# A change to a kernel

A Trainium2 kernel in raw Bass for eight cores. Each change is traced through the code before it is run; then its result is given, and at the end why.

## The inputs

From the reference program:

~~~python
kernel_name = 'mk_recurrent_d1_jaxref_1024_8ab2b6'
def setup_inputs(seed: int = 0):
    np.random.seed(seed)
    _w = jnp.asarray
    def _L0_attn_setup():
        import jax, jax.numpy as jnp
        import numpy as np
        D_MODEL = 1024
        NUM_HEADS = 16
        D_K = D_MODEL // NUM_HEADS
        ROPE_THETA = 10000.0
        def _apply_rope(t):
            S, dk = (t.shape[-2], t.shape[-1])
            inv_freq = 1.0 / ROPE_THETA ** (jnp.arange(0, dk, 2) / dk)
            angles = jnp.outer(jnp.arange(S), inv_freq)
            cos = jnp.repeat(jnp.cos(angles), 2, axis=-1).astype(t.dtype)
            sin = jnp.repeat(jnp.sin(angles), 2, axis=-1).astype(t.dtype)
            t_even = t[..., 0::2]
            t_odd = t[..., 1::2]
            t_rot = jnp.stack([-t_odd, t_even], axis=-1).reshape(t.shape)
            return t * cos + t_rot * sin
        key = jax.random.key(seed)
        kx, kq, kk, kv, ko = jax.random.split(key, 5)
        B, S = (4, 2048)
        std = (2.0 / (D_MODEL + D_MODEL)) ** 0.5
        def w(k):
            return jax.random.truncated_normal(k, -3.0, 3.0, (D_MODEL, D_MODEL), jnp.float32) * std
        return {'x': jax.random.normal(kx, (B, S, D_MODEL), jnp.float32), 'Wq': w(kq), 'Wk': w(kk), 'Wv': w(kv), 'Wo': w(ko)}
    _L0_attn_in = _L0_attn_setup()
    def _L0_ffn_setup():
        import jax, jax.numpy as jnp
        import numpy as np
        B, S, H, F, G = (8, 2048, 1024, 4096, 128)
        EPS = 1e-05
        def _dequant(q, scales, g):
            K, N = q.shape
            w = (q.astype(jnp.float32) - 128.0).reshape(K // g, g, N) * scales[:, None, :]
            return w.reshape(K, N)
        key = jax.random.key(seed)
        ks = jax.random.split(key, 8)
        x = jax.random.normal(ks[0], (B, S, H), dtype=jnp.float32)
        ln_gamma = jnp.ones((H,), jnp.float32)
        ln_beta = jnp.zeros((H,), jnp.float32)
        fc1_q = jax.random.randint(ks[1], (H, F), 0, 256, dtype=jnp.int32)
        fc2_q = jax.random.randint(ks[2], (F, H), 0, 256, dtype=jnp.int32)
        fc1_scales = jax.random.uniform(ks[3], (H // G, F), jnp.float32) * 0.02 + 0.001
        fc2_scales = jax.random.uniform(ks[4], (F // G, H), jnp.float32) * 0.02 + 0.001
        fc1_bias = jax.random.normal(ks[5], (F,), jnp.float32) * 0.02
        fc2_bias = jax.random.normal(ks[6], (H,), jnp.float32) * 0.02
        return {'x': x, 'ln_gamma': ln_gamma, 'ln_beta': ln_beta, 'fc1_q': fc1_q, 'fc1_scales': fc1_scales, 'fc1_bias': fc1_bias, 'fc2_q': fc2_q, 'fc2_scales': fc2_scales, 'fc2_bias': fc2_bias}
    _L0_ffn_in = _L0_ffn_setup()
    _d = {
        "L0_attn_x": _L0_attn_in["x"],
        "L0_attn_Wq": _L0_attn_in["Wq"],
        "L0_attn_Wk": _L0_attn_in["Wk"],
        "L0_attn_Wv": _L0_attn_in["Wv"],
        "L0_attn_Wo": _L0_attn_in["Wo"],
        "L0_ffn_ln_gamma": _L0_ffn_in["ln_gamma"],
        "L0_ffn_ln_beta": _L0_ffn_in["ln_beta"],
        "L0_ffn_fc1_q": _L0_ffn_in["fc1_q"],
        "L0_ffn_fc1_scales": _L0_ffn_in["fc1_scales"],
        "L0_ffn_fc1_bias": _L0_ffn_in["fc1_bias"],
        "L0_ffn_fc2_q": _L0_ffn_in["fc2_q"],
        "L0_ffn_fc2_scales": _L0_ffn_in["fc2_scales"],
        "L0_ffn_fc2_bias": _L0_ffn_in["fc2_bias"],
    }
    _x0 = _d["L0_attn_x"]
    _d["L0_attn_x"] = jax.random.normal(jax.random.fold_in(jax.random.key(seed), 1), (8, 2048, 1024), dtype=_x0.dtype)
    del _x0
    return _d
~~~

## The kernel

This version passes the check below. Parts that the changes do not touch are left out, as marked.

~~~python
import numpy as np
from contextlib import ExitStack
import concourse.bass as bass
import concourse.mybir as mybir
from concourse.bass_utils import run_bass_kernel_spmd
F32 = mybir.dt.float32
BF16 = mybir.dt.bfloat16
I32 = mybir.dt.int32
AF = mybir.ActivationFunctionType
ALU = mybir.AluOpType
AX = mybir.AxisListType
S = 2048
D = 1024
H = 16
DK = 64
F = 4096
NT = S // 128
NCH = D // 128
NFC = F // 128
NP = H // 2
EPS = 1e-5
LN8 = float(np.log(0.125))
BASE = 16896
TOP = 229344
def fap(t, dims, offset=0):
    return bass.AP(t, offset, [[t.shape[1], 128]] + [list(d) for d in dims])
LEAD = 40.0
LAST_FILL = 147
N_ATT = 48
class Waits:
    def __init__(self, e):
        self.e = e
        self.past = {}
    def wait_ge(self, sem, value):
        if self.past.get(sem.num, 0) < value:
            self.past[sem.num] = value
            self.e.wait_ge(sem, value)
    def at(self, ins, sem, value):
        if self.past.get(sem.num, 0) < value:
            self.past[sem.num] = value
            ins._wait_ge(sem, value)
        return ins
class Plan:
    def __init__(self):
        self.steps = [(m, qg, c) for m in range(NP) for qg in range(4) for c in range(2 * qg + 2)]
        self.front_late()
        self.make_order()
        self.make_steps()
    def front_late(self):
        late = []
        self.front = []
# ... lines 52 to 75 left out
        at = 0.0
        for what, m, part in blocks:
# ... lines 78 to 91 left out
        at = 0.0
# ... lines 93 to 102 left out
    def weight(self, m, qg, c):
        w = 1.8 if c == 2 * qg + 1 else 3.0 if c == 2 * qg else 3.2
        w += 5.5 if c == 0 else 0.5 if c == 1 else 0.0
        return 1.15 * w if m == 0 else w
    def make_steps(self):
        ns = len(self.steps)
        self.fill = {s: [] for s in range(-1, ns)}
        self.due = {s: [] for s in range(ns + 8)}
        self.dq = {}
        self.use = {}
# ... lines 113 to 124 left out
        def begin(key, b):
            self.bank[key] = b
            self.prior[key] = newest[b]
        def end(key, s):
            self.use[key] = len(self.use)
            self.step_of[key] = s
            newest[self.bank[key]] = self.use[key]
        def place(piece, s):
# ... lines 133 to 136 left out
            if piece[0] in "qv":
# ... lines 138 to 149 left out
                self.sq_read[(m, j, tg)] = sq_use
                if m == NP - 1:
                    if j == 1:
                        self.due[s + 3].append(("rope7", tg, 0))
                elif tg == 3:
                    sin = s + (4 if m == 5 else 5)
                    add = max(sin + 2, 20 * (m - 1))
                    self.due[sin].append(("sin", m, j))
                    self.due[sin + 1].append(("cos", m, j))
# ... lines 159 to 162 left out
            if piece[0] == "norm7" or (piece[0] == "norm" and piece != ("norm", 0, 1)):
                sq_use = self.use[piece]
        def fill_to(target, s):
            nonlocal filled
            while pieces and filled + 0.5 * pieces[0][0] <= target:
                cost, piece = pieces.pop(0)
                filled += cost
                place(piece, s)
        fill_to(LEAD, -1)
        done = 0
# ... lines 173 to 187 left out
def build_nc():
    nc = bass.Bass("TRN2", target_bir_lowering=False)
    nc.sbuf_base = TOP
    x_d = nc.dram_tensor("x", [S, D], F32, kind="ExternalInput")
    wq_d = nc.dram_tensor("wq", [NP * 128, D], F32, kind="ExternalInput")
    wk_d = nc.dram_tensor("wk", [NP * 128, D], F32, kind="ExternalInput")
    wv_d = nc.dram_tensor("wv", [D, D], F32, kind="ExternalInput")
    wo_d = nc.dram_tensor("wo", [D, D], F32, kind="ExternalInput")
    gam_d = nc.dram_tensor("ln_gamma", [128, NCH], F32, kind="ExternalInput")
    bet_d = nc.dram_tensor("ln_beta", [128, NCH], F32, kind="ExternalInput")
    q1_d = nc.dram_tensor("fc1_q", [NFC * 128, D], I32, kind="ExternalInput")
    s1_d = nc.dram_tensor("fc1_scales", [NFC, D], F32, kind="ExternalInput")
    b1_d = nc.dram_tensor("fc1_bias", [128, NFC], F32, kind="ExternalInput")
    q2_d = nc.dram_tensor("fc2_q", [F, D], I32, kind="ExternalInput")
    s2_d = nc.dram_tensor("fc2_scales", [NFC, D], F32, kind="ExternalInput")
    b2_d = nc.dram_tensor("fc2_bias", [D], F32, kind="ExternalInput")
    ang_d = nc.dram_tensor("angles", [96, S], F32, kind="ExternalInput")
    idn_d = nc.dram_tensor("ident", [128, 128], F32, kind="ExternalInput")
    msk_d = nc.dram_tensor("cmask", [128, 128], F32, kind="ExternalInput")
    out_d = nc.dram_tensor("out", [S, D], F32, kind="ExternalOutput")
    y_d = nc.dram_tensor("y_spill", [8 * 128, NFC * 256], BF16, kind="Internal")
    w1_d = nc.dram_tensor("w1_deq", [NFC * 128, D], BF16, kind="Internal")
    w2_d = nc.dram_tensor("w2_deq", [F, D], BF16, kind="Internal")
    g2_d = nc.dram_tensor("g2_row", [16, 128], F32, kind="Internal")
    def at(name, cols, dt, off):
        return nc.alloc_sbuf_tensor_at(name, [128, cols], dt, offset=off).ap().tensor
    pos = [BASE]
    def const(name, cols, dt, size):
        off = pos[0]
        pos[0] += (cols * size + 31) // 32 * 32
        return at(name, cols, dt, off)
# ... lines 219 to 244 left out
    def region(size):
        off = pos[0]
        pos[0] += size
        assert pos[0] <= TOP, pos[0]
        return off
    RA, RB, RC = region(32768), region(32768), region(32768)
    RD = region(16384)
    RE = region(20480)
    RF = region(12288)
    RG = region(18432)
    RH = region(8192)
    RI = region(8192)
    RK = region(20480)
# ... lines 258 to 260 left out
    qb = [[at(f"qk{i}{j}", S, BF16, RD + 8192 * i + 4096 * j) for j in range(2)] for i in range(2)]
    raw = [at(f"raw{j}", S, BF16, RE + 4096 * j) for j in range(2)]
    swp = [at(f"swp{j}", S, BF16, RE + 8192 + 4096 * j) for j in range(2)]
    sq = at("sq", S, BF16, RE + 16384)
    pbuf = [at(f"pb{i}", 1024, BF16, RF + 2048 * i) for i in range(6)]
    linv = [at(f"linv{i}", 512, F32, RG + 2048 * i) for i in range(2)]
    wqk = [[at(f"wqk{i}{j}", 1024, BF16, RH + 4096 * i + 2048 * j) for j in range(2)] for i in range(2)]
    cos_t = at("cos_t", S, BF16, RI)
    sin_t = at("sin_t", S, BF16, RI + 4096)
# ... lines 270 to 278 left out
    ang = at("ang_sb", S, F32, RG)
    wave = at("wave_sb", S, BF16, RG + 8192)
# ... lines 281 to 290 left out
    plan = Plan()
    steps = plan.steps
    ns = len(steps)
    n_kt = 2 * ns
    def use(*key):
        return plan.use[key] + 1
    n_use = len(plan.use)
    def last_v(p):
        return use("v", p, 7)
    def bound_no(m, tg=0):
        return m if m < NP - 1 else NP - 1 + tg
    def dq_set(k):
        return k % 3 if k < N_ATT else k % 2
    def dq_loaded(k):
        return 32 * (k // 3 + 1 if k < N_ATT else N_ATT // 3 + 1 + (k - N_ATT) // 2)
    n_jobs = 2 * NFC
    with ExitStack() as es:
        def sem(name):
            return es.enter_context(nc.semaphore(name))
        def sems(name, n):
            return [sem(f"{name}{i}") for i in range(n)]
        ps = [es.enter_context(nc.psum_tensor(f"ps{i}", [128, 1024], F32)) for i in range(4)]
        fb = [ps[3][:, 0:512], ps[3][:, 512:1024]]
        ring = [ps[i][:, 512 * j:512 * (j + 1)] for i in (0, 1) for j in (0, 1)]
        d_x, d_idn, d_msk, d_const, d_ang, d_wave = sems("d_x", 8), sem("d_idn"), sem("d_msk"), sem("d_const"), sem("d_ang"), sem("d_wave")
        d_wqk, d_wv, d_swp, d_swp0, d_swp7 = sems("d_wqk", 2), sems("d_wv", 4), sems("d_swp", 2), sems("d_swp0", 4), sems("d_swp7", 4)
        d_dqin, d_dqout, d_g2row, d_g2rep = sems("d_dqin", 3), sems("d_dqout", 3), sem("d_g2row"), sem("d_g2rep")
        d_w1, d_w2, d_wo, d_yout, d_y = sems("d_w1", 4), sem("d_w2"), sem("d_wo"), sems("d_yout", 3), sems("d_y", 3)
        d_xt, d_out = sems("d_xt", 2), sems("d_out", 2)
        s_set = sem("s_set")
        s_bn, s_ag, s_lnv, s_r1, s_nb, s_xnb, s_T, s_xn = (sem(n) for n in ("s_bn", "s_ag", "s_lnv", "s_r1", "s_nb", "s_xnb", "s_T", "s_xn"))
        s_sin, s_qk0, s_raw0, s_v0, s_v0out, s_sq0, s_cos0, s_rope0 = (sem(n) for n in ("s_sin", "s_qk0", "s_raw0", "s_v0", "s_v0out", "s_sq0", "s_cos0", "s_rope0"))
        s_use, s_evac, s_sq, s_cos, s_rope, s_sq7, s_cos7, s_rope7 = (sem(n) for n in ("s_use", "s_evac", "s_sq", "s_cos", "s_rope", "s_sq7", "s_cos7", "s_rope7"))
        s_run, s_bprod, s_bln, s_bexp, s_stb, s_g2p, s_g2e = (sem(n) for n in ("s_run", "s_bprod", "s_bln", "s_bexp", "s_stb", "s_g2p", "s_g2e"))
        s_sc, s_exp, s_mask, s_val, s_lns, s_li, s_o = (sem(n) for n in ("s_sc", "s_exp", "s_mask", "s_val", "s_lns", "s_li", "s_o"))
        s_dq, s_hg, s_h, s_fc1, s_silu = (sem(n) for n in ("s_dq", "s_hg", "s_h", "s_fc1", "s_silu"))
        s_op, s_fc2, s_res, s_z, s_gate, s_gs, s_fin = (sem(n) for n in ("s_op", "s_fc2", "s_res", "s_z", "s_gate", "s_gs", "s_fin"))
        def sync_prog(e):
            w = Waits(e)
            def load_x(t):
                if t >= 5:
                    w.wait_ge(s_xnb, t - 4)
                e.dma_start(out=xbuf[t % 8][:], in_=x_d[128 * t:128 * (t + 1), :]).then_inc(d_x[t % 8], 16)
            def dq_load(k):
# ... lines 335 to 337 left out
                if k < 3:
                    w.wait_ge(s_xnb, NT)
                    w.wait_ge(s_T, NT)
                    w.wait_ge(d_wave, 128)
                elif k < N_ATT:
                    w.wait_ge(s_dq, k - 2)
                else:
# ... lines 345 to 347 left out
            def dq_store(k):
                wt, c = divmod(k, NFC)
                w.wait_ge(s_dq, k + 1)
                e.dma_start(out=(w1_d, w2_d)[wt][128 * c:128 * (c + 1), :], in_=dqo[dq_set(k)][:]).then_inc(d_dqout[dq_set(k)], 16)
            def load_w1(f):
                w.wait_ge(*((s_use, use("q", NP - 1, 1, 3)) if f < 4 else (s_fc1, 4 * (f - 3))))
                if f < 3:
                    for k in (NFC - 1, NFC - 2, NFC - 3):
                        w.wait_ge(d_dqout[dq_set(k)], 16 * (k // 3 + 1))
                e.dma_start(out=w1t[f % 4][:], in_=w1_d[128 * f:128 * (f + 1), :]).then_inc(d_w1[f % 4], 16)
            def wait_stored():
                for k in (N_ATT - 1, N_ATT - 2, N_ATT - 3):
                    w.wait_ge(d_dqout[dq_set(k)], 16 * (k // 3 + 1))
            def load_y(g):
                if g == 0:
                    w.wait_ge(s_dq, n_jobs)
                    w.wait_ge(d_yout[(NFC - 4) % 3], 16 * ((NFC - 4) // 3 + 1))
                    e.dma_start(out=ybuf[0][:, 0:256 * (NFC - 3)], in_=y_d[0:128, 0:256 * (NFC - 3)]).then_inc(d_y[0], 16)
                    return
                w.wait_ge(*((s_fc1, 4 * NFC) if g < 3 else (s_fc2, 4 * (g - 2))))
                for f in (NFC - 1, NFC - 2, NFC - 3):
                    w.wait_ge(d_yout[f % 3], 16 * (f // 3 + 1))
                e.dma_start(out=ybuf[g % 3][:], in_=y_d[128 * g:128 * (g + 1), :]).then_inc(d_y[g % 3], 16)
            def load_xt(t):
                if t >= 2:
                    w.wait_ge(s_fin, 2 * t - 2)
                w.wait_ge(s_h, NCH)
                w.wait_ge(s_rope7, 4)
                e.dma_start(out=xt[t % 2][:], in_=x_d[128 * t:128 * (t + 1), :]).then_inc(d_xt[t % 2], 16)
            for t in range(5):
                load_x(t)
            e.dma_start(out=ang[0:96, :], in_=ang_d[:]).then_inc(d_ang, 16)
            for t in range(1, NT):
                if t + 4 < NT:
                    load_x(t + 4)
# ... lines 383 to 386 left out
            for s in range(ns):
# ... lines 388 to 395 left out
                if ("g2",) in plan.fill[s]:
                    w.wait_ge(s_evac, use("g2"))
                    e.dma_start(out=g2_d[:], in_=g2b[0:16, :]).then_inc(d_g2row, 16)
                if s == ns - 4:
# ... lines 400 to 433 left out
        def gpsimd_prog(e):
# ... lines 435 to 444 left out
            e.memset(hsel[64:128, 1:2], 1.0).then_inc(s_set, 1)
            def load_wqk(m):
                e.dma_start(out=wqk[m % 2][0][:], in_=wq_d[128 * m:128 * (m + 1), :]).then_inc(d_wqk[m % 2], 16)
                e.dma_start(out=wqk[m % 2][1][:], in_=wk_d[128 * m:128 * (m + 1), :]).then_inc(d_wqk[m % 2], 16)
            def load_wv(p):
                e.dma_start(out=fap(wv[p], [[256, NCH], [1, 256]]),
                            in_=bass.AP(wv_d, 256 * p, [[D, 128], [128 * D, NCH], [1, 256]])).then_inc(d_wv[p], 16)
            def exchange(j, lo, hi, done):
                for a, b in ((0, 32), (32, 0), (64, 96), (96, 64)):
                    e.dma_start(out=swp[j][a:a + 32, lo:hi], in_=raw[j][b:b + 32, lo:hi]).then_inc(done, 16)
            def exchange0(j, tg):
                w.wait_ge(s_raw0, 2 * tg + j + 1)
                exchange(j, 512 * tg, 512 * (tg + 1), d_swp0[tg])
            load_wqk(0)
            load_wv(0)
            for t in range(NT + 3):
# ... lines 461 to 463 left out
                    load_wqk(1)
                if t == 6:
                    w.wait_ge(s_sin, 1)
                    for r in range(0, 128, 32):
                        k = 32 if r % 64 == 0 else 64
                        e.dma_start(out=cos_t[r:r + 32, :], in_=wave[0:32, :]).then_inc(d_wave, 16)
                        e.dma_start(out=sin_t[r:r + 32, :], in_=wave[k:k + 32, :]).then_inc(d_wave, 16)
                for what, a, b in plan.front[t]:
                    if what == "raw":
                        exchange0(a, b)
            exchange0(0, 3)
            exchange0(1, 3)
            for s in range(-1, ns):
                if s in (3, 5, 7):
                    w.wait_ge(s_sc, 2 * s)
                    if s == 3:
                        w.wait_ge(s_qk0, 8)
                        load_wqk(2)
                    else:
                        load_wv(2 if s == 5 else 3)
                for piece in plan.fill[s]:
                    if piece[0] != "q" or piece[4] < NCH - 1:
                        continue
                    _, m, j, tg, _ = piece
                    if m == NP - 1:
                        w.wait_ge(s_evac, use("q", m, j, tg))
                        w.wait_ge(s_rope, 2 * (NP - 3) + j + 1)
                        exchange(j, 512 * tg, 512 * (tg + 1), d_swp7[tg])
                    elif tg == 3:
                        w.wait_ge(s_evac, use("q", m, j, 3))
                        if m > 1:
                            w.wait_ge(s_rope, 2 * (m - 2) + j + 1)
                        else:
                            w.wait_ge(s_rope0, 4)
                        exchange(j, 0, S, d_swp[j])
                        if j == 1 and m + 2 < NP:
                            w.wait_ge(s_use, use("q", m, 1, 3))
                            load_wqk(m + 2)
                if s == 100:
                    w.wait_ge(d_g2row, 16)
                    e.dma_start(out=g2_rep[:], in_=bass.AP(g2_d, 0, [[0, 128], [1, S]])).then_inc(d_g2rep, 16)
# ... lines 505 to 511 left out
        def scalar_prog(e):
            w = Waits(e)
            def stats(t):
                w.wait_ge(s_set, 1)
                w.at(e.activation(lnv[:, t:t + 1], mv[:, 2 * t + 1:2 * t + 2], AF.Ln, bias=eps[:, 0:1]),
                     s_ag, t + 1).then_inc(s_lnv, 1)
                w.at(e.activation(r1[:, t:t + 1], lnv[:, t:t + 1], AF.Exp, scale=-0.5), s_lnv, t + 1).then_inc(s_r1, 1)
            def norm(t):
                if t >= 2:
                    w.wait_ge(s_T, t - 1)
                w.at(e.activation(xnb[t % 2][:], xbuf[t % 8][:], AF.Identity, bias=nb[:, t:t + 1],
                                  scale=r1[:, t:t + 1]), s_nb, t + 1).then_inc(s_xnb, 1)
            def to_xn(t):
                w.at(e.activation(fap(xn, [[S, NCH], [1, 128]], offset=128 * t),
                                  fb[t % 2].bitcast(BF16).rearrange("p (a b) -> p a b", b=128), AF.Copy),
                     s_T, t + 1).then_inc(s_xn, 1)
            for t in range(NT + 2):
# ... lines 529 to 533 left out
                    to_xn(t - 2)
                if t == 6:
                    w.wait_ge(d_ang, 16)
                    e.activation(wave[0:96, :], ang[0:96, :], AF.Sin).then_inc(s_sin, 1)
            w.wait_ge(s_g2p, 2)
            e.activation(lnv[:], g2t[:], AF.Ln, bias=eps[:, 0:1]).then_inc(s_g2e, 1)
            w.wait_ge(s_g2e, 1)
            e.activation(g2t[:], lnv[:], AF.Exp, scale=-0.5).then_inc(s_g2e, 1)
            def bound(r):
                w.wait_ge(s_set, 2)
                w.at(e.activation(nm2[0:1, 3:4], nm2[0:1, 2:3], AF.Ln), s_bprod, r + 1).then_inc(s_bln, 1)
                w.at(e.activation(nm2[0:1, 2:3], nm2[0:1, 3:4], AF.Exp, scale=0.5, bias=ln8[0:1, 0:1]),
                     s_bln, r + 1).then_inc(s_bexp, 1)
            def probs(s, i):
                m, qg, c = steps[s]
                n_done = 2 * s + i
                kt = 2 * c + i
                off = max(0, 128 * (kt - 4 * qg))
                n = 512 - off
                w.wait_ge(s_evac, use("spread7", qg) if m == NP - 1 else use("spread", m))
                bias = negub7[:, qg:qg + 1] if m == NP - 1 else negub[:, m:m + 1]
                w.at(e.activation(fap(pbuf[n_done % 6], [[512, 2], [1, n]], offset=off),
                                  fap(ps[i], [[512, 2], [1, n]], offset=off), AF.Exp, bias=bias, scale=0.125),
                     s_sc, n_done + 1).then_inc(s_exp, 1)
            def inverse_sums(s):
                m, qg, c = steps[s]
                if c < 2 * qg + 1:
                    return
                g = 4 * m + qg
                if g >= 2:
                    w.wait_ge(s_o, g - 1)
                w.at(e.activation(linv[g % 2][:], ps[2][:, 512:1024], AF.Ln), s_val, s + 1).then_inc(s_lns, 1)
                w.at(e.activation(linv[g % 2][:], linv[g % 2][:], AF.Exp, scale=-1.0), s_lns, g + 1).then_inc(s_li, 1)
# ... lines 567 to 590 left out
        def vector_prog(e):
            w = Waits(e)
            def stats(t):
                o = 12 * (t % 2)
                w.at(e.bn_stats(bst[:, o:o + 6], xbuf[t % 8][:, 0:512]), d_x[t % 8], 16 * (t // 8 + 1))
                e.bn_stats(bst[:, o + 6:o + 12], xbuf[t % 8][:, 512:1024]).then_inc(s_bn, 1)
                w.at(e.bn_aggr(mv[:, 2 * t:2 * t + 2], bst[:, o:o + 12]), s_bn, t + 1).then_inc(s_ag, 1)
            def norm(t):
                w.at(e.tensor_scalar(nb[:, t:t + 1], mv[:, 2 * t:2 * t + 1], r1[:, t:t + 1], -1.0, ALU.mult, ALU.mult),
                     s_r1, t + 1).then_inc(s_nb, 1)
            def raw0(j, tg):
                w.at(e.tensor_copy(raw[j][:, 512 * tg:512 * (tg + 1)], ps[2][:, 512 * j:512 * (j + 1)]),
                     s_qk0, 2 * tg + j + 1).then_inc(s_raw0, 1)
            def v0_out(t2):
                w.at(e.tensor_copy(fap(v_tm, [[D, 2], [1, 256]], offset=2 * D * t2),
                                   ps[t2 % 2][:, 0:512].rearrange("p (a b) -> p a b", b=256)),
                     s_v0, t2 + 1).then_inc(s_v0out, 1)
            def square0(tg):
                lo, hi = 512 * tg, 512 * (tg + 1)
                w.at(e.tensor_mul(sq[:, lo:hi], raw[0][:, lo:hi], raw[0][:, lo:hi]), s_raw0, 2 * tg + 2).then_inc(s_sq0, 1)
                e.tensor_mul(sqb[:, lo:hi], raw[1][:, lo:hi], raw[1][:, lo:hi]).then_inc(s_sq0, 1)
            def products(lo, hi, target, s_prod, n, s_sum):
                for j in range(2):
                    e.tensor_mul(swp[j][:, lo:hi], swp[j][:, lo:hi], sin_t[:, lo:hi])
                    e.tensor_mul(raw[j][:, lo:hi], raw[j][:, lo:hi], cos_t[:, lo:hi]).then_inc(s_prod, 1)
                w.at(e.tensor_add(target[0][:, lo:hi], raw[0][:, lo:hi], swp[0][:, lo:hi]), s_prod, 2 * n + 1)
                w.at(e.tensor_add(target[1][:, lo:hi], raw[1][:, lo:hi], swp[1][:, lo:hi]), s_prod, 2 * n + 2).then_inc(s_sum, 1)
            def rope0(tg):
                w.wait_ge(d_swp0[tg], 128)
                w.wait_ge(d_wave, 128)
                products(512 * tg, 512 * (tg + 1), qb[0], s_cos0, tg, s_rope0)
            for t in range(NT + 3):
                if t < NT:
                    stats(t)
# ... lines 625 to 646 left out
            def dequantize(k, out):
                i = dq_set(k)
                w.wait_ge(s_xnb, NT)
                w.wait_ge(s_T, NT)
                w.wait_ge(d_wave, 128)
                if 3 <= k < N_ATT:
                    w.wait_ge(d_dqout[i], 16 * (k // 3))
                w.at(e.scalar_tensor_tensor(out, dqi[i][:], -128.0, dqs[i][:], ALU.add, ALU.mult),
                     d_dqin[i], dq_loaded(k)).then_inc(s_dq, 1)
            def unit_out(m, j, tg):
                n = use("q", m, j, tg)
                lo, hi = 512 * tg, 512 * (tg + 1)
                if m > 1:
                    w.wait_ge(s_rope, 2 * (m - 2) + j + 1)
                else:
                    w.wait_ge(s_rope0, tg + 1)
                w.at(e.tensor_copy(raw[j][:, lo:hi], fb[plan.bank["q", m, j, tg]]), s_use, n).then_inc(s_evac, 1)
                if m < NP - 1 and tg < 3:
                    return
                if plan.sq_read[m, j, tg] is not None:
                    w.wait_ge(s_use, plan.sq_read[m, j, tg] + 1)
                if m == NP - 1:
                    w.at(e.tensor_mul(sq[:, 512 * j:512 * (j + 1)], raw[j][:, lo:hi], raw[j][:, lo:hi]),
                         s_evac, n).then_inc(s_sq7, 1)
                else:
                    w.at(e.tensor_mul(sq[:], raw[j][:], raw[j][:]), s_evac, n).then_inc(s_sq, 1)
            def v_out(p, t2):
                w.at(e.tensor_copy(fap(v_tm, [[D, 2], [1, 256]], offset=2 * D * t2 + 256 * p),
                                   fb[plan.bank["v", p, t2]].rearrange("p (a b) -> p a b", b=256)),
                     s_use, use("v", p, t2)).then_inc(s_evac, 1)
            def norm_out(m, j):
                if j == 0 and m > 0:
                    w.wait_ge(s_use, use("rows", m - 1))
                w.at(e.reduce_max(nm[:, j:j + 1], fb[plan.bank["norm", m, j]], axis=AX.X),
                     s_use, use("norm", m, j)).then_inc(s_evac, 1)
            def norm7_out(tg):
                b = plan.bank["norm7", tg]
                w.at(e.reduce_max(nm7[0:64, tg:tg + 1], ps[3][0:64, 512 * b:512 * (b + 1)], axis=AX.X),
                     s_use, use("norm7", tg)).then_inc(s_evac, 1)
            def bound(r, pair):
                e.tensor_scalar(nm2[0:1, 2:3], pair[:, 0:1], pair[:, 1:2], 1e-18, ALU.mult, ALU.max).then_inc(s_bprod, 1)
                w.at(e.tensor_scalar(stb[0:1, 0:1], nm2[0:1, 2:3], 1.0, -1.0, ALU.add, ALU.mult),
                     s_bexp, r + 1).then_inc(s_stb, 1)
            def rows_out(m):
                n = use("rows", m)
                b = plan.bank["rows", m]
                w.at(e.reduce_max(nm2[0:1, 0:2], ps[3][0:1, 512 * b:512 * b + 256].rearrange("p (a b) -> p a b", b=128),
                                  axis=AX.X), s_use, n).then_inc(s_evac, 1)
                w.wait_ge(s_evac, n)
                bound(m, nm2[0:1, 0:2])
            def rows7_out(tg):
                n = use("rows7", tg)
                b = plan.bank["rows7", tg]
                w.at(e.reduce_max(run7[0:1, 0:2] if tg == 0 else run7[0:1, 2:4],
                                  ps[3][0:1, 512 * b:512 * b + 64].rearrange("p (a b) -> p a b", b=32),
                                  axis=AX.X), s_use, n).then_inc(s_evac, 1)
                w.wait_ge(s_evac, n)
                if tg > 0:
                    e.tensor_max(run7[0:1, 0:2], run7[0:1, 0:2], run7[0:1, 2:4]).then_inc(s_run, 1)
                    w.wait_ge(s_run, tg)
                bound(NP - 1 + tg, run7[0:1, 0:2])
            def spread_out(key, dst):
                w.at(e.tensor_copy(dst, fb[plan.bank[key]][:, 0:1]), s_use, use(*key)).then_inc(s_evac, 1)
            def g2_out():
                w.wait_ge(s_use, use("g2"))
                b = plan.bank["g2",]
                e.tensor_copy(g2b[0:16, :], ps[3][0:16, 512 * b:512 * b + 128]).then_inc(s_evac, 1)
            def filler(piece):
                kind = piece[0]
# ... lines 716 to 731 left out
                elif kind == "g2":
                    g2_out()
            def rope_sin(m, j):
                w.wait_ge(d_wave, 128)
                w.at(e.tensor_mul(swp[j][:], swp[j][:], sin_t[:]), d_swp[j], 64 * m)
            def rope_cos(m, j):
                e.tensor_mul(raw[j][:], raw[j][:], cos_t[:]).then_inc(s_cos, 1)
            def rope_add(m, j):
                if m >= 2:
                    w.wait_ge(s_sc, 40 * (m - 1))
                w.at(e.tensor_add(qb[m % 2][j][:], raw[j][:], swp[j][:]), s_cos, 2 * (m - 1) + j + 1).then_inc(s_rope, 1)
            def rope7(tg):
                w.wait_ge(d_swp7[tg], 128)
                w.wait_ge(s_sc, 40 * (NP - 2))
                products(512 * tg, 512 * (tg + 1), qb[(NP - 1) % 2], s_cos7, tg, s_rope7)
            def gain(fc):
                w.wait_ge(d_g2rep, 16)
                w.wait_ge(s_use, use("q", NP - 1, 1, 3))
                e.tensor_mul(xn[:, S * fc:S * (fc + 1)], xn[:, S * fc:S * (fc + 1)], g2_rep[:]).then_inc(s_hg, 1)
            def shift(fc):
                w.at(e.tensor_scalar(xn[:, S * fc:S * (fc + 1)], xn[:, S * fc:S * (fc + 1)], gam[:, fc:fc + 1],
                                     bet[:, fc:fc + 1], ALU.mult, ALU.add), s_hg, fc + 1).then_inc(s_h, 1)
            def masks(s):
                m, qg, c = steps[s]
                for kt in (2 * c, 2 * c + 1):
                    off = 128 * (kt - 4 * qg)
                    if off < 0:
                        continue
                    p = pbuf[(2 * s + kt - 2 * c) % 6]
                    diag = fap(p, [[512, 2], [1, 128]], offset=off)
                    w.wait_ge(d_msk, 16)
                    w.at(e.tensor_mul(diag, diag, fap(msk, [[0, 2], [1, 128]])), s_exp, 2 * s + kt - 2 * c + 1).then_inc(s_mask, 1)
            def scale(s):
                m, qg, c = steps[s]
                if c < 2 * qg + 1:
                    return
                g = 4 * m + qg
                w.wait_ge(s_xnb, NT)
                if m == 4:
                    w.wait_ge(s_v0, 8)
                elif m > 4:
                    w.wait_ge(s_use, last_v(m - 4))
                w.at(e.tensor_mul(o_fm[:, S * m + 512 * qg:S * m + 512 * (qg + 1)], ps[2][:, 0:512], linv[g % 2][:]),
                     s_li, g + 1).then_inc(s_o, 1)
# ... lines 776 to 806 left out
            for t in range(NT):
# ... lines 808 to 818 left out
                for hf in range(2):
# ... lines 820 to 822 left out
                    w.at(e.scalar_tensor_tensor(ff[:, lo:hi], z[:, lo:hi], 0.5, ff[:, lo:hi], ALU.mult, ALU.add),
                         s_fc2, n).then_inc(s_z, 1)
                    w.at(e.tensor_mul(ff[:, lo:hi], ff[:, lo:hi], sp[:, lo:hi]), s_gate, n).then_inc(s_gs, 1)
                    w.at(e.tensor_add(ff[:, lo:hi], ff[:, lo:hi], xx[:, lo:hi]), s_gs, n).then_inc(s_fin, 1)
        def tensor_prog(e):
            w = Waits(e)
            def transposes(t):
                pt = fb[t % 2].bitcast(BF16)
                w.wait_ge(d_idn, 16)
                if t >= 2:
                    w.wait_ge(s_xn, t - 1)
                for fc in range(NCH):
                    last = w.at(e.transpose(pt[:, 128 * fc:128 * (fc + 1)], xnb[t % 2][:, 128 * fc:128 * (fc + 1)], idn[:]),
                                s_xnb, t + 1)
                last.then_inc(s_T, 1)
            def qk0(j, tg):
                p = ps[2][:, 512 * j:512 * (j + 1)]
                w.wait_ge(d_wqk[0], 32)
                w.wait_ge(s_xn, 4 * tg + 4)
                if tg >= 1:
                    w.wait_ge(s_raw0, 2 * (tg - 1) + j + 1)
                for fc in range(NCH):
                    last = e.matmul(p, wqk[0][j][:, 128 * fc:128 * (fc + 1)], xn[:, S * fc + 512 * tg:S * fc + 512 * (tg + 1)],
                                    start=(fc == 0), stop=(fc == NCH - 1))
                last.then_inc(s_qk0, 1)
            def v_piece(z, p, t, u, fc, free):
                for r in (0, 64):
                    last = e.matmul(z[r:r + 64, 256 * u:256 * (u + 1)], xn[:, S * fc + 128 * t + r:S * fc + 128 * t + r + 64],
                                    wv[p][:, 256 * fc:256 * (fc + 1)], start=(fc == 0), stop=(fc == NCH - 1),
                                    tile_position=(0, r), skip_group_check=True)
                    if (u, fc) == (0, 0):
                        free(last)
                return last
            def v0(t2):
                w.wait_ge(d_wv[0], 16)
                w.wait_ge(s_xn, 2 * t2 + 2)
                for u in range(2):
                    for fc in range(NCH):
                        last = v_piece(ps[t2 % 2][:, 0:512], 0, 2 * t2 + u, u, fc, lambda ins: w.at(ins, s_v0out, t2 - 1))
                last.then_inc(s_v0, 1)
# ... lines 863 to 875 left out
            def bank_free(key, ins):
                if plan.prior[key] is None:
                    return w.at(ins, s_xn, NT - 1 + plan.bank[key])
                return w.at(ins, s_evac, plan.prior[key] + 1)
# ... lines 880 to 893 left out
            def v_unit(p, t2, u, fc):
                key = ("v", p, t2)
                if (u, fc) == (0, 0):
                    w.wait_ge(d_wv[p], 16)
                    w.wait_ge(s_xn, 2 * t2 + 2)
                last = v_piece(fb[plan.bank[key]], p, 2 * t2 + u, u, fc, lambda ins: bank_free(key, ins))
                if (u, fc) == (1, NCH - 1):
                    last.then_inc(s_use, 1)
# ... lines 902 to 915 left out
            def rows(m):
                key = ("rows", m)
                b = plan.bank[key]
                w.wait_ge(s_evac, use("norm", m, 0))
                w.wait_ge(s_evac, use("norm", m, 1))
                w.wait_ge(d_const, 80)
                bank_free(key, e.transpose(ps[3][0:1, 512 * b:512 * b + 128], nm[:, 0:1], idn_f[:]))
                e.transpose(ps[3][0:1, 512 * b + 128:512 * b + 256], nm[:, 1:2], idn_f[:]).then_inc(s_use, 1)
            def spread(key, r):
                w.wait_ge(s_stb, r + 1)
                bank_free(key, e.matmul(fb[plan.bank[key]][:, 0:1], ones_row[0:1, :], stb[0:1, 0:1], start=True,
                                        stop=True)).then_inc(s_use, 1)
            def norms7(tg):
                key = ("norm7", tg)
                b = plan.bank[key]
                w.wait_ge(s_sq7, 2 * tg + 2)
                for j in range(2):
                    last = e.matmul(ps[3][32 * j:32 * (j + 1), 512 * b:512 * (b + 1)], hsel[:], sq[:, 512 * j:512 * (j + 1)],
                                    start=True, stop=True, tile_position=(0, 32 * j), skip_group_check=True)
                    bank_free(key, last)
                last.then_inc(s_use, 1)
            def rows7(tg):
                key = ("rows7", tg)
                b = plan.bank[key]
                w.wait_ge(s_evac, use("norm7", tg))
                bank_free(key, e.transpose(ps[3][0:1, 512 * b:512 * b + 64], nm7[0:64, tg:tg + 1],
                                           idn_f[0:64, 0:64])).then_inc(s_use, 1)
            def g2_rows():
                key = ("g2",)
                b = plan.bank[key]
                w.wait_ge(s_g2e, 2)
                w.wait_ge(d_const, 80)
                bank_free(key, e.transpose(ps[3][0:16, 512 * b:512 * b + 128], g2t[:, 0:16], idn_f[:])).then_inc(s_use, 1)
# ... lines 949 to 988 left out
            def values(s):
                m, qg, c = steps[s]
                g = 4 * m + qg
                K = 4 * qg + 4
                p = m // 2
                w.wait_ge(*((s_v0out, c + 1) if p == 0 else (s_evac, use("v", p, c))))
                for what in range(2):
                    for i in range(2):
# ... lines 997 to 999 left out
                        if kt == 0 and g > 0:
                            w.wait_ge((s_o, s_lns)[what], g)
                        for jj in range(2):
                            v_at = 1024 * kt + 64 * (2 * m + jj)
# ... lines 1004 to 1051 left out
            def fc2(t):
# ... lines 1053 to 1057 left out
                if t >= 2:
                    w.wait_ge(s_z, 2 * (t - 1))
                w.wait_ge(s_evac, n_use)
                for hf in range(2):
                    lo, hi = 512 * hf, 512 * (hf + 1)
# ... lines 1063 to 1083 left out
_CONST_CACHE = {}
def _constants():
# ... lines 1086 to 1089 left out
    ang = np.outer(inv_freq, np.arange(S, dtype=np.float64))
    def wrap(a):
        a = (a + np.pi) % (2 * np.pi) - np.pi
        return np.clip(a, -3.1415925, 3.1415925).astype(np.float32)
    s = wrap(ang)
    _CONST_CACHE.update(
        angles=np.concatenate([wrap(ang + np.pi / 2), -s, s], axis=0),
        ident=np.eye(128, dtype=np.float32),
        cmask=(np.arange(128)[:, None] <= np.arange(128)[None, :]).astype(np.float32),
        wperm=np.array([64 * h + 2 * k + par for h in range(H) for par in range(2) for k in range(32)]),
    )
    return _CONST_CACHE
def kernel(L0_attn_x, L0_attn_Wq, L0_attn_Wk, L0_attn_Wv, L0_attn_Wo,
           L0_ffn_ln_gamma, L0_ffn_ln_beta, L0_ffn_fc1_q, L0_ffn_fc1_scales,
           L0_ffn_fc1_bias, L0_ffn_fc2_q, L0_ffn_fc2_scales, L0_ffn_fc2_bias):
    c = _constants()
    x = np.ascontiguousarray(np.asarray(L0_attn_x, dtype=np.float32))
    def pairs(w):
        w = np.asarray(w, np.float32)[:, c["wperm"]].reshape(NCH, 128, NP, 128)
        return np.ascontiguousarray(w.transpose(2, 1, 0, 3).reshape(NP * 128, D))
    q1 = np.asarray(L0_ffn_fc1_q, np.int32).reshape(NCH, 128, NFC, 128)
    s1 = np.asarray(L0_ffn_fc1_scales, np.float32).reshape(NCH, NFC, 128)
    shared = {
        "wq": pairs(L0_attn_Wq),
        "wk": pairs(L0_attn_Wk),
        "wv": np.ascontiguousarray(np.asarray(L0_attn_Wv, np.float32)),
        "wo": np.ascontiguousarray(np.asarray(L0_attn_Wo, np.float32)),
        "ln_gamma": np.ascontiguousarray(np.asarray(L0_ffn_ln_gamma, np.float32).reshape(NCH, 128).T),
        "ln_beta": np.ascontiguousarray(np.asarray(L0_ffn_ln_beta, np.float32).reshape(NCH, 128).T),
        "fc1_q": np.ascontiguousarray(q1.transpose(2, 1, 0, 3).reshape(NFC * 128, D)),
        "fc1_scales": np.ascontiguousarray(s1.transpose(1, 0, 2).reshape(NFC, D)),
        "fc1_bias": np.ascontiguousarray(np.asarray(L0_ffn_fc1_bias, np.float32).reshape(NFC, 128).T),
        "fc2_q": np.ascontiguousarray(np.asarray(L0_ffn_fc2_q, np.int32)),
        "fc2_scales": np.ascontiguousarray(np.asarray(L0_ffn_fc2_scales, np.float32)),
        "fc2_bias": np.ascontiguousarray(np.asarray(L0_ffn_fc2_bias, np.float32)),
        "angles": c["angles"], "ident": c["ident"], "cmask": c["cmask"],
    }
    in_maps = [dict(shared, x=np.ascontiguousarray(x[b])) for b in range(8)]
    nc = build_nc()
    res = run_bass_kernel_spmd(nc, in_maps, core_ids=list(range(8)))
    return np.stack([res.results[b]["out"] for b in range(8)], axis=0)
~~~

## The check

Each version is built for the chip and then run in the instruction-level simulator with its race detector on. The run must end, and the outputs must be finite and agree with the reference within bounds. A version can fail by a data race, a semaphore race, a deadlock, NaN or inf, wrong values, a read of memory that it has not written, or a refusal by the build. The simulator fills memory that was never written with NaN and refuses most reads of bytes that still belong to an earlier tile.

## Change 1, to the kernel above

~~~diff
--- before.py
+++ after.py
@@ -20,6 +20,7 @@
 NP = H // 2
 EPS = 1e-5
 LN8 = float(np.log(0.125))
+SWAP = [i ^ 16 for i in range(32)]
 BASE = 16896
 TOP = 229344
 def fap(t, dims, offset=0):
@@ -150,9 +151,9 @@
                 self.sq_read[(m, j, tg)] = sq_use
                 if m == NP - 1:
                     if j == 1:
-                        self.due[s + 3].append(("rope7", tg, 0))
+                        self.due[s + 2].append(("rope7", tg, 0))
                 elif tg == 3:
-                    sin = s + (4 if m == 5 else 5)
+                    sin = s + 2
                     add = max(sin + 2, 20 * (m - 1))
                     self.due[sin].append(("sin", m, j))
                     self.due[sin + 1].append(("cos", m, j))
@@ -201,7 +202,7 @@
     q2_d = nc.dram_tensor("fc2_q", [F, D], I32, kind="ExternalInput")
     s2_d = nc.dram_tensor("fc2_scales", [NFC, D], F32, kind="ExternalInput")
     b2_d = nc.dram_tensor("fc2_bias", [D], F32, kind="ExternalInput")
-    ang_d = nc.dram_tensor("angles", [96, S], F32, kind="ExternalInput")
+    ang_d = nc.dram_tensor("angles", [128, S], F32, kind="ExternalInput")
     idn_d = nc.dram_tensor("ident", [128, 128], F32, kind="ExternalInput")
     msk_d = nc.dram_tensor("cmask", [128, 128], F32, kind="ExternalInput")
     out_d = nc.dram_tensor("out", [S, D], F32, kind="ExternalOutput")
@@ -261,6 +262,8 @@
     qb = [[at(f"qk{i}{j}", S, BF16, RD + 8192 * i + 4096 * j) for j in range(2)] for i in range(2)]
     raw = [at(f"raw{j}", S, BF16, RE + 4096 * j) for j in range(2)]
     swp = [at(f"swp{j}", S, BF16, RE + 8192 + 4096 * j) for j in range(2)]
+    rawf = [at(f"rawf{j}", S // 2, F32, RE + 4096 * j) for j in range(2)]
+    swpf = [at(f"swpf{j}", S // 2, F32, RE + 8192 + 4096 * j) for j in range(2)]
     sq = at("sq", S, BF16, RE + 16384)
     pbuf = [at(f"pb{i}", 1024, BF16, RF + 2048 * i) for i in range(6)]
     linv = [at(f"linv{i}", 512, F32, RG + 2048 * i) for i in range(2)]
@@ -313,13 +316,13 @@
         fb = [ps[3][:, 0:512], ps[3][:, 512:1024]]
         ring = [ps[i][:, 512 * j:512 * (j + 1)] for i in (0, 1) for j in (0, 1)]
         d_x, d_idn, d_msk, d_const, d_ang, d_wave = sems("d_x", 8), sem("d_idn"), sem("d_msk"), sem("d_const"), sem("d_ang"), sem("d_wave")
-        d_wqk, d_wv, d_swp, d_swp0, d_swp7 = sems("d_wqk", 2), sems("d_wv", 4), sems("d_swp", 2), sems("d_swp0", 4), sems("d_swp7", 4)
+        d_wqk, d_wv = sems("d_wqk", 2), sems("d_wv", 4)
         d_dqin, d_dqout, d_g2row, d_g2rep = sems("d_dqin", 3), sems("d_dqout", 3), sem("d_g2row"), sem("d_g2rep")
         d_w1, d_w2, d_wo, d_yout, d_y = sems("d_w1", 4), sem("d_w2"), sem("d_wo"), sems("d_yout", 3), sems("d_y", 3)
         d_xt, d_out = sems("d_xt", 2), sems("d_out", 2)
         s_set = sem("s_set")
         s_bn, s_ag, s_lnv, s_r1, s_nb, s_xnb, s_T, s_xn = (sem(n) for n in ("s_bn", "s_ag", "s_lnv", "s_r1", "s_nb", "s_xnb", "s_T", "s_xn"))
-        s_sin, s_qk0, s_raw0, s_v0, s_v0out, s_sq0, s_cos0, s_rope0 = (sem(n) for n in ("s_sin", "s_qk0", "s_raw0", "s_v0", "s_v0out", "s_sq0", "s_cos0", "s_rope0"))
+        s_sin, s_swp0, s_swp, s_swp7, s_qk0, s_raw0, s_v0, s_v0out, s_sq0, s_cos0, s_rope0 = (sem(n) for n in ("s_sin", "s_swp0", "s_swp", "s_swp7", "s_qk0", "s_raw0", "s_v0", "s_v0out", "s_sq0", "s_cos0", "s_rope0"))
         s_use, s_evac, s_sq, s_cos, s_rope, s_sq7, s_cos7, s_rope7 = (sem(n) for n in ("s_use", "s_evac", "s_sq", "s_cos", "s_rope", "s_sq7", "s_cos7", "s_rope7"))
         s_run, s_bprod, s_bln, s_bexp, s_stb, s_g2p, s_g2e = (sem(n) for n in ("s_run", "s_bprod", "s_bln", "s_bexp", "s_stb", "s_g2p", "s_g2e"))
         s_sc, s_exp, s_mask, s_val, s_lns, s_li, s_o = (sem(n) for n in ("s_sc", "s_exp", "s_mask", "s_val", "s_lns", "s_li", "s_o"))
@@ -338,7 +341,7 @@
                 if k < 3:
                     w.wait_ge(s_xnb, NT)
                     w.wait_ge(s_T, NT)
-                    w.wait_ge(d_wave, 128)
+                    w.wait_ge(d_wave, 64)
                 elif k < N_ATT:
                     w.wait_ge(s_dq, k - 2)
                 else:
@@ -376,7 +379,7 @@
                 e.dma_start(out=xt[t % 2][:], in_=x_d[128 * t:128 * (t + 1), :]).then_inc(d_xt[t % 2], 16)
             for t in range(5):
                 load_x(t)
-            e.dma_start(out=ang[0:96, :], in_=ang_d[:]).then_inc(d_ang, 16)
+            e.dma_start(out=ang[:], in_=ang_d[:]).then_inc(d_ang, 16)
             for t in range(1, NT):
                 if t + 4 < NT:
                     load_x(t + 4)
@@ -449,12 +452,6 @@
             def load_wv(p):
                 e.dma_start(out=fap(wv[p], [[256, NCH], [1, 256]]),
                             in_=bass.AP(wv_d, 256 * p, [[D, 128], [128 * D, NCH], [1, 256]])).then_inc(d_wv[p], 16)
-            def exchange(j, lo, hi, done):
-                for a, b in ((0, 32), (32, 0), (64, 96), (96, 64)):
-                    e.dma_start(out=swp[j][a:a + 32, lo:hi], in_=raw[j][b:b + 32, lo:hi]).then_inc(done, 16)
-            def exchange0(j, tg):
-                w.wait_ge(s_raw0, 2 * tg + j + 1)
-                exchange(j, 512 * tg, 512 * (tg + 1), d_swp0[tg])
             load_wqk(0)
             load_wv(0)
             for t in range(NT + 3):
@@ -464,15 +461,9 @@
                     load_wqk(1)
                 if t == 6:
                     w.wait_ge(s_sin, 1)
-                    for r in range(0, 128, 32):
-                        k = 32 if r % 64 == 0 else 64
-                        e.dma_start(out=cos_t[r:r + 32, :], in_=wave[0:32, :]).then_inc(d_wave, 16)
-                        e.dma_start(out=sin_t[r:r + 32, :], in_=wave[k:k + 32, :]).then_inc(d_wave, 16)
-                for what, a, b in plan.front[t]:
-                    if what == "raw":
-                        exchange0(a, b)
-            exchange0(0, 3)
-            exchange0(1, 3)
+                    for r in (0, 64):
+                        e.dma_start(out=cos_t[r:r + 64, :], in_=wave[0:64, :]).then_inc(d_wave, 16)
+                        e.dma_start(out=sin_t[r:r + 64, :], in_=wave[64:128, :]).then_inc(d_wave, 16)
             for s in range(-1, ns):
                 if s in (3, 5, 7):
                     w.wait_ge(s_sc, 2 * s)
@@ -485,20 +476,9 @@
                     if piece[0] != "q" or piece[4] < NCH - 1:
                         continue
                     _, m, j, tg, _ = piece
-                    if m == NP - 1:
-                        w.wait_ge(s_evac, use("q", m, j, tg))
-                        w.wait_ge(s_rope, 2 * (NP - 3) + j + 1)
-                        exchange(j, 512 * tg, 512 * (tg + 1), d_swp7[tg])
-                    elif tg == 3:
-                        w.wait_ge(s_evac, use("q", m, j, 3))
-                        if m > 1:
-                            w.wait_ge(s_rope, 2 * (m - 2) + j + 1)
-                        else:
-                            w.wait_ge(s_rope0, 4)
-                        exchange(j, 0, S, d_swp[j])
-                        if j == 1 and m + 2 < NP:
-                            w.wait_ge(s_use, use("q", m, 1, 3))
-                            load_wqk(m + 2)
+                    if tg == 3 and j == 1 and m + 2 < NP:
+                        w.wait_ge(s_use, use("q", m, 1, 3))
+                        load_wqk(m + 2)
                 if s == 100:
                     w.wait_ge(d_g2row, 16)
                     e.dma_start(out=g2_rep[:], in_=bass.AP(g2_d, 0, [[0, 128], [1, S]])).then_inc(d_g2rep, 16)
@@ -534,7 +514,7 @@
                     to_xn(t - 2)
                 if t == 6:
                     w.wait_ge(d_ang, 16)
-                    e.activation(wave[0:96, :], ang[0:96, :], AF.Sin).then_inc(s_sin, 1)
+                    e.activation(wave[:], ang[:], AF.Sin).then_inc(s_sin, 1)
             w.wait_ge(s_g2p, 2)
             e.activation(lnv[:], g2t[:], AF.Ln, bias=eps[:, 0:1]).then_inc(s_g2e, 1)
             w.wait_ge(s_g2e, 1)
@@ -609,16 +589,18 @@
                 lo, hi = 512 * tg, 512 * (tg + 1)
                 w.at(e.tensor_mul(sq[:, lo:hi], raw[0][:, lo:hi], raw[0][:, lo:hi]), s_raw0, 2 * tg + 2).then_inc(s_sq0, 1)
                 e.tensor_mul(sqb[:, lo:hi], raw[1][:, lo:hi], raw[1][:, lo:hi]).then_inc(s_sq0, 1)
-            def products(lo, hi, target, s_prod, n, s_sum):
+            def products(lo, hi, target, s_turn, s_prod, n, s_sum):
                 for j in range(2):
-                    e.tensor_mul(swp[j][:, lo:hi], swp[j][:, lo:hi], sin_t[:, lo:hi])
+                    e.stream_shuffle(swpf[j][:, lo // 2:hi // 2], rawf[j][:, lo // 2:hi // 2], SWAP).then_inc(s_turn, 1)
+                for j in range(2):
+                    w.at(e.tensor_mul(swp[j][:, lo:hi], swp[j][:, lo:hi], sin_t[:, lo:hi]), s_turn, 2 * n + j + 1)
                     e.tensor_mul(raw[j][:, lo:hi], raw[j][:, lo:hi], cos_t[:, lo:hi]).then_inc(s_prod, 1)
                 w.at(e.tensor_add(target[0][:, lo:hi], raw[0][:, lo:hi], swp[0][:, lo:hi]), s_prod, 2 * n + 1)
                 w.at(e.tensor_add(target[1][:, lo:hi], raw[1][:, lo:hi], swp[1][:, lo:hi]), s_prod, 2 * n + 2).then_inc(s_sum, 1)
             def rope0(tg):
-                w.wait_ge(d_swp0[tg], 128)
-                w.wait_ge(d_wave, 128)
-                products(512 * tg, 512 * (tg + 1), qb[0], s_cos0, tg, s_rope0)
+                w.wait_ge(s_raw0, 2 * tg + 2)
+                w.wait_ge(d_wave, 64)
+                products(512 * tg, 512 * (tg + 1), qb[0], s_swp0, s_cos0, tg, s_rope0)
             for t in range(NT + 3):
                 if t < NT:
                     stats(t)
@@ -648,7 +630,7 @@
                 i = dq_set(k)
                 w.wait_ge(s_xnb, NT)
                 w.wait_ge(s_T, NT)
-                w.wait_ge(d_wave, 128)
+                w.wait_ge(d_wave, 64)
                 if 3 <= k < N_ATT:
                     w.wait_ge(d_dqout[i], 16 * (k // 3))
                 w.at(e.scalar_tensor_tensor(out, dqi[i][:], -128.0, dqs[i][:], ALU.add, ALU.mult),
@@ -732,8 +714,13 @@
                 elif kind == "g2":
                     g2_out()
             def rope_sin(m, j):
-                w.wait_ge(d_wave, 128)
-                w.at(e.tensor_mul(swp[j][:], swp[j][:], sin_t[:]), d_swp[j], 64 * m)
+                w.wait_ge(d_wave, 64)
+                if m > 1:
+                    w.wait_ge(s_rope, 2 * (m - 2) + j + 1)
+                else:
+                    w.wait_ge(s_rope0, 4)
+                w.at(e.stream_shuffle(swpf[j][:], rawf[j][:], SWAP), s_evac, use("q", m, j, 3)).then_inc(s_swp, 1)
+                w.at(e.tensor_mul(swp[j][:], swp[j][:], sin_t[:]), s_swp, 2 * (m - 1) + j + 1)
             def rope_cos(m, j):
                 e.tensor_mul(raw[j][:], raw[j][:], cos_t[:]).then_inc(s_cos, 1)
             def rope_add(m, j):
@@ -741,9 +728,10 @@
                     w.wait_ge(s_sc, 40 * (m - 1))
                 w.at(e.tensor_add(qb[m % 2][j][:], raw[j][:], swp[j][:]), s_cos, 2 * (m - 1) + j + 1).then_inc(s_rope, 1)
             def rope7(tg):
-                w.wait_ge(d_swp7[tg], 128)
+                w.wait_ge(s_evac, use("q", NP - 1, 1, tg))
+                w.wait_ge(s_rope, 2 * (NP - 2))
                 w.wait_ge(s_sc, 40 * (NP - 2))
-                products(512 * tg, 512 * (tg + 1), qb[(NP - 1) % 2], s_cos7, tg, s_rope7)
+                products(512 * tg, 512 * (tg + 1), qb[(NP - 1) % 2], s_swp7, s_cos7, tg, s_rope7)
             def gain(fc):
                 w.wait_ge(d_g2rep, 16)
                 w.wait_ge(s_use, use("q", NP - 1, 1, 3))
@@ -1092,11 +1080,12 @@
         a = (a + np.pi) % (2 * np.pi) - np.pi
         return np.clip(a, -3.1415925, 3.1415925).astype(np.float32)
     s = wrap(ang)
+    c = wrap(ang + np.pi / 2)
     _CONST_CACHE.update(
-        angles=np.concatenate([wrap(ang + np.pi / 2), -s, s], axis=0),
+        angles=np.concatenate([c[:16], c[:16], c[16:], c[16:], -s[:16], s[:16], -s[16:], s[16:]], axis=0),
         ident=np.eye(128, dtype=np.float32),
         cmask=(np.arange(128)[:, None] <= np.arange(128)[None, :]).astype(np.float32),
-        wperm=np.array([64 * h + 2 * k + par for h in range(H) for par in range(2) for k in range(32)]),
+        wperm=np.array([64 * h + 2 * k + par for h in range(H) for b in range(2) for par in range(2) for k in range(16 * b, 16 * b + 16)]),
     )
     return _CONST_CACHE
 def kernel(L0_attn_x, L0_attn_Wq, L0_attn_Wk, L0_attn_Wv, L0_attn_Wo,
~~~

### Trace

1. Hunks in order.
- `SWAP = [i ^ 16 ...]`: a 32-entry list.
- Plan: `rope7` due `s + 2` (was `s + 3`); `sin` due `s + 2` (was `s + 4` or `s + 5`).
- `ang_d` becomes [128, S].
- `rawf`, `swpf`: F32 views, S//2 columns, at the offsets of `raw` and `swp`.
- `d_swp`, `d_swp0`, `d_swp7` (10 semaphores) removed; `s_swp0`, `s_swp`, `s_swp7` added.
- `d_wave` waits go from 128 to 64 (dq_load, rope0, dequantize, rope_sin).
- `ang` load covers 128 partitions.
- gpsimd: `exchange`, `exchange0` removed; wave replication is four DMAs of 64 partitions; the filler loop keeps only `load_wqk(m + 2)`.
- Sin runs over all of `wave`.
- `products`, `rope0`, `rope_sin`, `rope7`: vector shuffles replace the DMAs.
- `_constants`: `angles` and `wperm` reordered.

2. Layout arithmetic. New `wperm` per head: for b, par, k in 16b..16b+15. Partitions 0-15 hold even elements k=0-15, 16-31 odd k=0-15, 32-47 even k=16-31, 48-63 odd k=16-31. Head 2 repeats at 64. The partner of partition i is therefore i^16, always inside one 32-partition group, which `SWAP` expresses. Cosine rows are `c[:16], c[:16], c[16:], c[16:]`, matching k. Sine rows are `-s[:16], s[:16], -s[16:], s[16:]`: even rows get odd times -sin, odd rows get even times +sin, which is the reference rotation. Eight blocks of 16 rows make 128, the new `ang_d` shape. `wave[0:64]` goes to both halves of `cos_t`, `wave[64:128]` to both halves of `sin_t`. Queries and keys use one permutation and `hsel` still sums 64 rows per head, so scores and norms are unaffected. `-s` stays inside the clip range.

3. Is the shuffle operand legal and value-preserving? `rawf[j]` is F32 at `RE + 4096*j`, 1024 columns, 4096 bytes: exactly `raw[j]`. Slices `lo // 2:hi // 2` for tg=0 are 0:256, tg=3 768:1024, bytes 1024*tg to 1024*(tg+1), the same as bf16 columns 512*tg to 512*(tg+1). Both operands are SBUF, 128 partitions, 4-byte aligned, one input. The Trainium skill's Vector engine page lists STREAM_SHUFFLE with a 32-way permute and fp32 operands. Two bf16 values form one fp32 whose exponent is that of the upper one; the values are finite, so no NaN arises. An exactly zero upper half would make a subnormal; even a flush there would touch isolated elements.

4. Wave semaphore. Four DMAs at 16 each reach 64; every printed wait is now 64. The first read of `cos_t`/`sin_t` in rope0 waits 64. The source is ordered by `s_sin` 1, raised by the activation that writes all of `wave`, which waits `d_ang` 16 for all 128 partitions. Whether an unprinted line still waits 128 cannot be seen; each of the four printed former uses was edited.

5. rope0, first and last trips. `w.wait_ge(s_raw0, 2 * tg + 2)`: tg=0 needs 2, tg=3 needs 8; `raw0` gives one per j on the vector queue. It must precede rope0 in program order; before, the exchange waited `2*tg + j + 1` on the same semaphore and rope0 waited on that exchange, so that order was already necessary. Both shuffles then raise `s_swp0` to 2tg+1 and 2tg+2. `tensor_mul(swp[j])` waits 2n+j+1: tg=0 gives 1, 2; tg=3 gives 7, 8. This wait is needed here because that engine's automatic DRAIN after every op does not make a same-engine read-after-write safe. The in-place cosine multiply of `raw[j]` follows the multiply that waited for the shuffle, so the shuffle has finished reading. `s_prod` counting is unchanged.

6. rope_sin for m=1, 4, 6. For m=1 it waits `s_rope0` 4; for m=4, j=1, `s_rope` 6; for m=6, j=1, `s_rope` 10. These cover the last readers of `swp[j]`, namely, for m > 1, rope_add(m-1, j), which raises `s_rope` to 2(m-2)+j+1, and for m=1 the adds of rope0, which raise `s_rope0`. Could that self-deadlock? `unit_out(m, j, tg)` waits the same values before it writes `raw[j]`, so rope_add(m-1), or for m=1 rope0, must already come earlier on the queue. The raw data is covered by `s_evac` `use("q", m, j, 3)`, already met at unit_out's `sq` multiply. `s_swp` rises 2(m-1)+j+1 in the order (m,0), (m,1), the order on which `s_cos` counts already. m=1 expects 1, 2; m=4 expects 7, 8; m=6 expects 11, 12. No gap.

7. Earlier due step. Could rope_sin come before its unit_out on the vector queue? A piece filled at s gets `sin` at s+2; `filler`'s calling step is left out, so the exact margin is not visible. If evacuation falls at s or s+1, s+2 is later. rope_cos one step on writes `raw[j]`; its readers are the `sq` multiply, earlier on the same queue, and the shuffle, whose end rope_sin waited for. rope_add is due `max(sin + 2, 20 * (m - 1))` and waits `s_sc` 40(m-1): at vector step 20(m-1) that asks for scores through the preceding step, which do not need the current vector step. For m=6: step 100, 200 scores. That closes.

8. rope7. It waits `s_evac` `use("q", 7, 1, tg)`, which also covers j=0 when its use is earlier; `s_rope` 12, equal to six heads pairs times two; and `s_sc` 240. unit_out(7,1,·) already waited `s_rope` 12, so rope_add(6) is earlier on the queue. `s_sc` 240 requires scores through step 119. Moving one step earlier matters only if the piece were placed near step 117; fill is paced to `LAST_FILL = 147` and pair 7's queries are used from step 140, so placement is expected well after 120, though placement lines are partly left out. `s_swp7` counts 1, 2 to 7, 8, matching 2n+j+1. The written columns differ from those that unit_out for tg+1 touches.

9. Removed gpsimd waits: `s_raw0`, `s_evac`, `s_rope`, `s_rope0`. What remains: `load_wqk(m + 2)` waits `s_use` of the last pair-m matmul, the true last reader of `wqk[m % 2]`; m=1 loads 3, m=5 loads 7. `load_wqk(2)` keeps `s_qk0` 8. `load_wv(2)` waits `s_sc` 10, and scores follow the first rope. `g2_rep` waits `d_g2row`, which follows a vector evacuation after rope0(0) to rope0(2). The stale-DMA hazards on `raw` (exchange reading while cosine overwrites) vanish with the DMAs.

10. Later reuse: `load_xt` waits `s_rope7` 4, which follows every rope7 shuffle. `ang` and `wave` gain only partitions within columns they already owned. `s_rope` waiters outside the change see unchanged counts.

11. Weighing. No printed line shows a fault. The riskiest new access is the in-place `raw` cosine multiply after the shuffle reads it, closed by `s_turn, 2 * n + j + 1` and by `s_swp, 2 * (m - 1) + j + 1`. The residual risk is a self-wait from the earlier due steps, with part of the plan unseen. The forecast is a pass.

Verdict before the run: it passes the check (chance of passing: 82 in 100).

### Result

The version read memory that it had not written, or went out of bounds.

~~~text
RuntimeError: Attempt to read data for sbuf tensor rawf0_80 (id: 43) accessed memory that's potentially conflicting with
  - raw0_76 (line 214, 
~~~

## Trying a fix

The message, cut after "(line 214,", refuses a read through tensor `rawf0_80` because its bytes potentially conflict with `raw0_76`. The change adds `rawf[j]` at `RE + 4096 * j`, exactly the bytes of `raw[j]`. `raw0` and `unit_out` write these bytes as `raw[j]`; the new `stream_shuffle` in `products`, first reached from `rope0`, reads them as `rawf[j]`, a separate allocation that never wrote them. Semaphores do not alter that ownership. `rope_sin` makes the same slip, and `swpf` makes the reverse one: the shuffle writes `swpf[j]` and the sine multiply reads `swp[j]`. The repair must keep one tensor for writer and reader, and can retain the F32 element width. Bitcasting slices of `raw` and `swp` does so, as `fb[t % 2].bitcast(BF16)` already does.

~~~diff
--- before.py
+++ after.py
@@ -263,6 +263,4 @@
     raw = [at(f"raw{j}", S, BF16, RE + 4096 * j) for j in range(2)]
     swp = [at(f"swp{j}", S, BF16, RE + 8192 + 4096 * j) for j in range(2)]
-    rawf = [at(f"rawf{j}", S // 2, F32, RE + 4096 * j) for j in range(2)]
-    swpf = [at(f"swpf{j}", S // 2, F32, RE + 8192 + 4096 * j) for j in range(2)]
     sq = at("sq", S, BF16, RE + 16384)
     pbuf = [at(f"pb{i}", 1024, BF16, RF + 2048 * i) for i in range(6)]
@@ -592,5 +590,5 @@
             def products(lo, hi, target, s_turn, s_prod, n, s_sum):
                 for j in range(2):
-                    e.stream_shuffle(swpf[j][:, lo // 2:hi // 2], rawf[j][:, lo // 2:hi // 2], SWAP).then_inc(s_turn, 1)
+                    e.stream_shuffle(swp[j][:, lo:hi].bitcast(F32), raw[j][:, lo:hi].bitcast(F32), SWAP).then_inc(s_turn, 1)
                 for j in range(2):
                     w.at(e.tensor_mul(swp[j][:, lo:hi], swp[j][:, lo:hi], sin_t[:, lo:hi]), s_turn, 2 * n + j + 1)
@@ -720,5 +718,5 @@
                 else:
                     w.wait_ge(s_rope0, 4)
-                w.at(e.stream_shuffle(swpf[j][:], rawf[j][:], SWAP), s_evac, use("q", m, j, 3)).then_inc(s_swp, 1)
+                w.at(e.stream_shuffle(swp[j][:].bitcast(F32), raw[j][:].bitcast(F32), SWAP), s_evac, use("q", m, j, 3)).then_inc(s_swp, 1)
                 w.at(e.tensor_mul(swp[j][:], swp[j][:], sin_t[:]), s_swp, 2 * (m - 1) + j + 1)
             def rope_cos(m, j):
~~~

All writes and reads of the raw and swapped data now name `raw[j]` and `swp[j]`, so no alias remains to conflict. The 512-column and 2048-column slices hold 256 and 1024 F32 words at 4-byte boundaries; space and counts stay unchanged. The printed bitcast narrows a PSUM element, while this one widens an SBUF element, which is the new risk. An early due step hidden by the first fault is a smaller one. A pass is expected. Chance of passing: 84 in 100.

The patched version passed the check.

The pass confirms that both shuffles run on bitcasts of `raw` and `swp`, and that no hidden early-due fault showed; it was not run on a chip. The patch changes names only: addresses, element width, counts and waits are as before, so it quiets the check while the program does the same. It gives up nothing of the change. The `swpf` half was not tested alone.

## Why change 1 failed

The rule comes from the message and the stated check: most reads, under one tensor, of bytes that still belong to another are refused, whatever the semaphores order. Before the change, the exchange DMAs and the multiplies all used `raw[j]` and `swp[j]`, one owner each. Addresses, strides and semaphores are the same with the second names and with the bitcasts, and `s_raw0` and `s_evac` order the reads, so the code shows only the checker objecting.

The trace in hindsight. Step 3 went wrong. It noted "`rawf[j]` is F32 at `RE + 4096*j`, 1024 columns, 4096 bytes: exactly `raw[j]`" and counted the overlap as proof of legality. It never asked which tensor owns those bytes when the shuffle reads them. The kernel also prints the safe form: `fb[t % 2].bitcast(BF16)` reinterprets a tensor without a second allocation.

Step 1 had already called `rawf` and `swpf` "F32 views", although `at` makes each an allocation of its own through `alloc_sbuf_tensor_at`. Step 11 ranked the in-place cosine multiply as the riskiest access; the aliased read came first. Its "No printed line shows a fault" is false too, since the diff prints both the second allocation and the shuffle that reads it.

A smaller point: step 8's claim that placement is "expected well after 120" remains an estimate. The layout of step 2, the 64 count of step 4 and the shuffle's semaphore counts in steps 5, 6 and 8 hold, and the patched version keeps them.

To carry over. When a change adds a second `alloc_sbuf_tensor_at` name over live bytes to change the dtype, find the write made under that same name before its first read; a bitcast of the written tensor keeps one owner.
